# Pool pacing fills between row gathers in the two combine stages (`fetch_rows`/`combine1` and `gnn1`)

A Trainium2 kernel in raw Bass, reviewed for correctness before it was run.

## The reference

~~~python
import numpy as np
import jax
import jax.numpy as jnp
def _softmax(x, axis=-1):
    return jax.nn.softmax(x, axis=axis)
def _gelu(x):
    return jax.nn.gelu(x, approximate=True)
def _silu(x):
    return jax.nn.silu(x)
def _sigmoid(x):
    return jax.nn.sigmoid(x)
def _layernorm(x, axis=-1, eps=1e-05):
    m = jnp.mean(x, axis=axis, keepdims=True)
    v = jnp.var(x, axis=axis, keepdims=True)
    return (x - m) / jnp.sqrt(v + eps)
def _scatter_add(tgt, idx, src, axis=0):
    return tgt.at[idx].add(src)
def _segment_sum(src, seg, n):
    return jax.ops.segment_sum(src, seg, n)
kernel_name = 'mk_adj_ffn_d2_adj_r2_d70013'
def setup_inputs(seed: int=0):
    np.random.seed(seed)
    _w = jnp.asarray
    def _rec_inputs():
        import jax
        import jax.numpy as jnp
        _gk = jax.random.key(seed)
        x = -0.0003929 + 0.9999 * jax.random.normal(jax.random.fold_in(_gk, 1), (128, 64, 128), jnp.float32)
        _a = jax.random.bernoulli(jax.random.fold_in(_gk, 2), 0.125, (64, 64))
        _a = jnp.logical_or(_a, jnp.swapaxes(_a, -1, -2))
        _a = jnp.logical_or(_a, jnp.eye(64, dtype=bool))
        _af = _a.astype(jnp.float32)
        _d = jnp.maximum(_af.sum(-1), 1.0) ** (-0.5)
        _af = _af * _d[..., :, None] * _d[..., None, :]
        adj = _af
        return (x, adj)
    x, adj = _rec_inputs()
    def _L0_gnn_setup():
        import jax, jax.numpy as jnp
        import numpy as np
        B, N, D_IN, HID, D_OUT = (64, 512, 128, 128, 128)
        key = jax.random.key(seed)
        kf, ka, kw1, kw2 = jax.random.split(key, 4)
        features = jax.random.normal(kf, (B, N, D_IN), dtype=jnp.float32)
        A = jax.random.uniform(ka, (N, N), dtype=jnp.float32)
        A = 0.5 * (A + A.T)
        lim1 = float(np.sqrt(6.0 / (D_IN + HID)))
        lim2 = float(np.sqrt(6.0 / (HID + D_OUT)))
        W1 = jax.random.uniform(kw1, (D_IN, HID), minval=-lim1, maxval=lim1, dtype=jnp.float32)
        b1 = jnp.zeros((HID,), jnp.float32)
        W2 = jax.random.uniform(kw2, (HID, D_OUT), minval=-lim2, maxval=lim2, dtype=jnp.float32)
        b2 = jnp.zeros((D_OUT,), jnp.float32)
        return {'features': features, 'A': A, 'W1': W1, 'b1': b1, 'W2': W2, 'b2': b2}
    _L0_gnn_all = _L0_gnn_setup()
    _L0_gnn_in = {k: v for k, v in _L0_gnn_all.items() if k in ('W1', 'b1', 'W2', 'b2')}
    del _L0_gnn_all
    def _L0_ffn_setup():
        import jax, jax.numpy as jnp
        import numpy as np
        TOP_K = 2
        key = jax.random.key(seed)
        ks = jax.random.split(key, 4)
        B, L, D, H, E = (8, 2048, 128, 512, 8)
        s = 0.02
        return {'x': jax.random.normal(ks[0], (B, L, D), jnp.float32), 'Wg': jax.random.normal(ks[1], (D, E), jnp.float32) * s, 'bg': jnp.zeros((E,), jnp.float32), 'W1': jax.random.normal(ks[2], (E, D, H), jnp.float32) * s, 'b1': jnp.zeros((E, H), jnp.float32), 'W2': jax.random.normal(ks[3], (E, H, D), jnp.float32) * s, 'b2': jnp.zeros((E, D), jnp.float32)}
    _L0_ffn_all = _L0_ffn_setup()
    _L0_ffn_in = {k: v for k, v in _L0_ffn_all.items() if k in ('Wg', 'bg', 'W1', 'b1', 'W2', 'b2')}
    del _L0_ffn_all
    def _L1_gnn_setup():
        import jax, jax.numpy as jnp
        import numpy as np
        B, T, D, H = (64, 1024, 128, 128)
        MAX_SKIP = 4
        def _lstm_last(Wih, Whh, bih, bhh, xs):
            N, _, Hd = xs.shape
            bias = bih + bhh
            def step(carry, x_t):
                h, c = carry
                g = x_t @ Wih.T + h @ Whh.T + bias
                i, f, gg, o = jnp.split(g, 4, axis=-1)
                c = jax.nn.sigmoid(f) * c + jax.nn.sigmoid(i) * jnp.tanh(gg)
                h = jax.nn.sigmoid(o) * jnp.tanh(c)
                return ((h, c), None)
            init = (jnp.zeros((N, Hd), xs.dtype), jnp.zeros((N, Hd), xs.dtype))
            (h_last, _), _ = jax.lax.scan(step, init, jnp.swapaxes(xs, 0, 1))
            return h_last
        key = jax.random.key(seed)
        ks = jax.random.split(key, 8)
        s = 0.05
        x = jax.random.normal(ks[0], (B, T, D), jnp.float32)
        adj = jax.random.uniform(ks[1], (T, T), jnp.float32) / T
        Wg0 = jax.random.normal(ks[2], (D, H), jnp.float32) * s
        bg0 = jnp.zeros((H,), jnp.float32)
        Wg1 = jax.random.normal(ks[3], (H, H), jnp.float32) * s
        bg1 = jnp.zeros((H,), jnp.float32)
        Wih = jax.random.normal(ks[4], (MAX_SKIP, 4 * H, H), jnp.float32) * s
        Whh = jax.random.normal(ks[5], (MAX_SKIP, 4 * H, H), jnp.float32) * s
        bih = jax.random.normal(ks[6], (MAX_SKIP, 4 * H), jnp.float32) * s
        bhh = jax.random.normal(ks[7], (MAX_SKIP, 4 * H), jnp.float32) * s
        return dict(x=x, adj=adj, Wg0=Wg0, bg0=bg0, Wg1=Wg1, bg1=bg1, Wih=Wih, Whh=Whh, bih=bih, bhh=bhh)
    _L1_gnn_all = _L1_gnn_setup()
    _L1_gnn_in = {k: v for k, v in _L1_gnn_all.items() if k in ('Wg0', 'bg0', 'Wg1', 'bg1', 'Wih', 'Whh', 'bih', 'bhh')}
    del _L1_gnn_all
    def _L1_ffn_setup():
        import jax, jax.numpy as jnp
        import numpy as np
        C = 128
        HID = 512
        E = 8
        TEMP = 1.0
        key = jax.random.key(seed)
        ks = jax.random.split(key, 7)
        x = jax.random.normal(ks[0], (8, 8192, C), dtype=jnp.float32)
        W1 = jax.random.normal(ks[1], (C, HID), dtype=jnp.float32) * 0.02
        b1 = jnp.zeros((HID,), dtype=jnp.float32)
        Wg = jax.random.normal(ks[2], (HID, E), dtype=jnp.float32) * 0.02
        bg = jnp.zeros((E,), dtype=jnp.float32)
        Wd = jax.random.normal(ks[3], (E, HID, C), dtype=jnp.float32) * 0.02
        bd = jnp.zeros((E, C), dtype=jnp.float32)
        return {'x': x, 'W1': W1, 'b1': b1, 'Wg': Wg, 'bg': bg, 'Wd': Wd, 'bd': bd}
    _L1_ffn_all = _L1_ffn_setup()
    _L1_ffn_in = {k: v for k, v in _L1_ffn_all.items() if k in ('W1', 'b1', 'Wg', 'bg', 'Wd', 'bd')}
    del _L1_ffn_all
    return {'x': x, 'adj': adj, 'L0_gnn_W1': _L0_gnn_in['W1'], 'L0_gnn_b1': _L0_gnn_in['b1'], 'L0_gnn_W2': _L0_gnn_in['W2'], 'L0_gnn_b2': _L0_gnn_in['b2'], 'L0_ffn_Wg': _L0_ffn_in['Wg'], 'L0_ffn_bg': _L0_ffn_in['bg'], 'L0_ffn_W1': _L0_ffn_in['W1'], 'L0_ffn_b1': _L0_ffn_in['b1'], 'L0_ffn_W2': _L0_ffn_in['W2'], 'L0_ffn_b2': _L0_ffn_in['b2'], 'L1_gnn_Wg0': _L1_gnn_in['Wg0'], 'L1_gnn_bg0': _L1_gnn_in['bg0'], 'L1_gnn_Wg1': _L1_gnn_in['Wg1'], 'L1_gnn_bg1': _L1_gnn_in['bg1'], 'L1_gnn_Wih': _L1_gnn_in['Wih'], 'L1_gnn_Whh': _L1_gnn_in['Whh'], 'L1_gnn_bih': _L1_gnn_in['bih'], 'L1_gnn_bhh': _L1_gnn_in['bhh'], 'L1_ffn_W1': _L1_ffn_in['W1'], 'L1_ffn_b1': _L1_ffn_in['b1'], 'L1_ffn_Wg': _L1_ffn_in['Wg'], 'L1_ffn_bg': _L1_ffn_in['bg'], 'L1_ffn_Wd': _L1_ffn_in['Wd'], 'L1_ffn_bd': _L1_ffn_in['bd']}
def reference(x, adj, L0_gnn_W1, L0_gnn_b1, L0_gnn_W2, L0_gnn_b2, L0_ffn_Wg, L0_ffn_bg, L0_ffn_W1, L0_ffn_b1, L0_ffn_W2, L0_ffn_b2, L1_gnn_Wg0, L1_gnn_bg0, L1_gnn_Wg1, L1_gnn_bg1, L1_gnn_Wih, L1_gnn_Whh, L1_gnn_bih, L1_gnn_bhh, L1_ffn_W1, L1_ffn_b1, L1_ffn_Wg, L1_ffn_bg, L1_ffn_Wd, L1_ffn_bd):
    import jax
    import jax.numpy as jnp
    def _L0_gnn_ref(features, A, W1, b1, W2, b2):
        import jax, jax.numpy as jnp
        import numpy as np
        B, N, D_IN, HID, D_OUT = (64, 512, 128, 128, 128)
        deg = jnp.sum(A, axis=0) + jnp.sum(A, axis=1) - jnp.diagonal(A)
        d_inv_sqrt = jnp.where(deg > 0, jax.lax.rsqrt(deg), 0.0)
        L = jnp.diag(deg) - A
        L_norm = d_inv_sqrt[:, None] * L * d_inv_sqrt[None, :]
        _, U = jnp.linalg.eigh(L_norm)
        agg = jnp.einsum('mn,bnd->bmd', U.T, features)
        h = jax.nn.relu(agg @ W1 + b1)
        out = h @ W2 + b2
        return jnp.einsum('nm,bmd->bnd', U, out)
    def _L0_ffn_ref(x, Wg, bg, W1, b1, W2, b2):
        import jax, jax.numpy as jnp
        import numpy as np
        TOP_K = 2
        B, L, D = x.shape
        E = W1.shape[0]
        xf = x.reshape(-1, D)
        gate_logits = xf @ Wg + bg
        top_w, top_i = jax.lax.top_k(gate_logits, TOP_K)
        top_w = jax.nn.softmax(top_w, axis=-1)
        w_dense = jnp.sum(jax.nn.one_hot(top_i, E, dtype=xf.dtype) * top_w[..., None], axis=1)
        out = jnp.zeros_like(xf)
        for e in range(E):
            h = jax.nn.gelu(xf @ W1[e] + b1[e], approximate=False)
            out = out + w_dense[:, e:e + 1] * (h @ W2[e] + b2[e])
        return out.reshape(B, L, D)
    def _L1_gnn_ref(x, adj, Wg0, bg0, Wg1, bg1, Wih, Whh, bih, bhh):
        import jax, jax.numpy as jnp
        import numpy as np
        B, T, D, H = (64, 1024, 128, 128)
        MAX_SKIP = 4
        def _lstm_last(Wih, Whh, bih, bhh, xs):
            N, _, Hd = xs.shape
            bias = bih + bhh
            def step(carry, x_t):
                h, c = carry
                g = x_t @ Wih.T + h @ Whh.T + bias
                i, f, gg, o = jnp.split(g, 4, axis=-1)
                c = jax.nn.sigmoid(f) * c + jax.nn.sigmoid(i) * jnp.tanh(gg)
                h = jax.nn.sigmoid(o) * jnp.tanh(c)
                return ((h, c), None)
            init = (jnp.zeros((N, Hd), xs.dtype), jnp.zeros((N, Hd), xs.dtype))
            (h_last, _), _ = jax.lax.scan(step, init, jnp.swapaxes(xs, 0, 1))
            return h_last
        h = jax.nn.relu(jnp.einsum('ts,bsh->bth', adj, x @ Wg0 + bg0))
        h = jax.nn.relu(jnp.einsum('ts,bsh->bth', adj, h @ Wg1 + bg1))
        Bv, Tv, Hd = h.shape
        for p in range(1, MAX_SKIP + 1):
            nw = Tv // p
            wins = h[:, :nw * p, :].reshape(Bv * nw, p, Hd)
            last = _lstm_last(Wih[p - 1], Whh[p - 1], bih[p - 1], bhh[p - 1], wins)
            idx = jnp.arange(nw) * p + (p - 1)
            h = h.at[:, idx, :].set(last.reshape(Bv, nw, Hd))
        return h
    def _L1_ffn_ref(x, W1, b1, Wg, bg, Wd, bd):
        import jax, jax.numpy as jnp
        import numpy as np
        C = 128
        HID = 512
        E = 8
        TEMP = 1.0
        orig_shape = x.shape
        xf = x.reshape(-1, orig_shape[-1])
        H = jax.nn.gelu(xf @ W1 + b1, approximate=False)
        probs = jax.nn.softmax((H @ Wg + bg) / TEMP, axis=-1)
        assign = jnp.argmax(probs, axis=-1)
        out = jnp.zeros_like(xf)
        for e in range(Wd.shape[0]):
            y = H @ Wd[e] + bd[e]
            sel = (assign == e)[:, None]
            out = out + jnp.where(sel, probs[:, e:e + 1] * y, 0.0)
        return out.reshape(orig_shape)
    x = x + _L0_gnn_ref(_layernorm(x, axis=-1), adj, L0_gnn_W1, L0_gnn_b1, L0_gnn_W2, L0_gnn_b2)
    x = x + _L0_ffn_ref(_layernorm(x, axis=-1), L0_ffn_Wg, L0_ffn_bg, L0_ffn_W1, L0_ffn_b1, L0_ffn_W2, L0_ffn_b2)
    x = x + _L1_gnn_ref(_layernorm(x, axis=-1), adj, L1_gnn_Wg0, L1_gnn_bg0, L1_gnn_Wg1, L1_gnn_bg1, L1_gnn_Wih, L1_gnn_Whh, L1_gnn_bih, L1_gnn_bhh)
    x = x + _L1_ffn_ref(_layernorm(x, axis=-1), L1_ffn_W1, L1_ffn_b1, L1_ffn_Wg, L1_ffn_bg, L1_ffn_Wd, L1_ffn_bd)
    return x
_drawn_inputs = setup_inputs
def setup_inputs(seed=0):
    import zlib
    import numpy as np
    out = dict(_drawn_inputs(seed))
    spreads = {'L0_gnn_b1': (0.0, 0.1),
     'L0_gnn_b2': (0.0, 0.1),
     'L0_ffn_bg': (0.0, 0.1),
     'L0_ffn_b1': (0.0, 0.576),
     'L0_ffn_b2': (0.0, 0.1),
     'L1_gnn_bg0': (0.0, 0.8),
     'L1_gnn_bg1': (0.0, 0.8),
     'L1_ffn_b1': (0.0, 0.8),
     'L1_ffn_bg': (0.0, 0.543),
     'L1_ffn_bd': (0.0, 0.691)}
    factors = {'L1_gnn_Wg0': 8.0,
     'L1_gnn_Wg1': 8.0,
     'L1_gnn_Wih': 8.0,
     'L1_gnn_Whh': 8.0,
     'L1_gnn_bih': 3.488,
     'L1_gnn_bhh': 3.54,
     'L1_ffn_W1': 4.98,
     'L1_ffn_Wg': 4.887,
     'L1_ffn_Wd': 8.0}
    for name, (base, spread) in spreads.items():
        noise = np.random.default_rng([zlib.crc32(name.encode()), seed]).standard_normal(out[name].shape)
        drawn = base * np.exp(spread * noise) if base else spread * noise
        out[name] = jnp.asarray(drawn.astype(out[name].dtype))
    for name, factor in factors.items():
        out[name] = (out[name] * factor).astype(out[name].dtype)
    return out
~~~

## The kernel before

This version passed the check below.

Parts that the change does not touch are left out, as marked.

~~~python
from contextlib import ExitStack
import concourse.bass as bass
from concourse import mybir
F32 = mybir.dt.float32
I32 = mybir.dt.int32
BF16 = mybir.dt.bfloat16
ALU = mybir.AluOpType
ACT = mybir.ActivationFunctionType
AX = mybir.AxisListType
ds = bass.ds
P = 128
N = 64
D = 128
B = 128
TILES = B * N // P
GT = 4
GROUPS = TILES // GT
GC = GT * P
HID = 512
C = HID // P
E = 8
EPS = 1e-5
SKIPS = 4
GATES = 4
FETCHES = GT
SLOT_TILE = 2 * P
SLOTS0 = (2 * B * N + E * (SLOT_TILE - 1)) // SLOT_TILE * SLOT_TILE
SLOTS1 = -(-((B * N + E * (P - 1)) // P * P) // SLOT_TILE) * SLOT_TILE
CONSTS = 11 + E
IROW = max(SLOTS0 // P, P)
BIAS_ROWS = SKIPS * GATES + E * C + C + 1
STEPS = N - 2
HALF = N // 2
SECT = 64
PASSES = 3
LEAVES = (0, 10, 20, 27, HALF)
RANGE, MARGIN = 2.002, 1e-3
REACH = 3e-7
CLOSE = 3e-5
SEED = 1597463007.0
AHEAD = 8
TINY = 1e-30
NUDGE = 1e-15
HUGE = 1e12
STRETCH = 4.0
NOW = STEPS // 2
EARLY = (PASSES - 1) * (len(LEAVES) - 2)
AT_ROOT = GROUPS - 1
ORDER = (1, 0, 2, 3)
class Shared:
    pass
class Chain:
    def __init__(self, eng, sem):
        self.eng, self.sem, self.n = eng, sem, 0
    def __call__(self, ins):
        ins.then_inc(self.sem, 1)
        self.n += 1
        self.eng.wait_ge(self.sem, self.n)
    def put(self, ins):
        ins.then_inc(self.sem, 1)
        self.n += 1
        return self.n
    def need(self, n):
        if n:
            self.eng.wait_ge(self.sem, n)
    def reset(self):
        if self.n:
            self.eng.wait_ge(self.sem, self.n)
            self.eng.sem_inc(self.sem, -self.n)
        self.n = 0
def sweep(eng, step, last=GROUPS):
    for g in range(3):
        step(g, g % 2, g // 2)
    turns = (last - 4) // 2
    with eng.Fori(0, turns) as i:
        step(i * 2 + 3, 1, i + 1)
        step(i * 2 + 4, 0, i + 2)
    for g in range(2 * turns + 3, last + 1):
        step(g, g % 2, g // 2)
def dot(dve, junk, a, b, out):
    return dve.tensor_tensor_reduce(out=junk, in0=a, in1=b, scale=1.0, scalar=0.0, op0=ALU.mult, op1=ALU.add,
                                    accum_out=out)
def spectrum(nc, k, sem, A, loads, x_tok):
    with ExitStack() as own:
        def sb(name, shape, dtype=F32):
            return own.enter_context(nc.sbuf_tensor("h_" + name, shape, dtype))
        def col(name, rows=P):
            return sb(name, [rows, 1])[:, :]
        pivot, minus = sb("pivot", [P, P]), sb("minus", [P, N])
        M = sb("M", [N, P])
        x, xs, y, ny, q, v = (sb(n, [P, N]) for n in ("x", "xs", "y", "ny", "q", "v"))
        junk, junk_s, junk_x, junk_m, junk_h = (sb(n, [P, N]) for n in ("junk", "junk_s", "junk_x", "junk_m", "junk_h"))
        CB = sb("CB", [P, N])
        half_B, root = sb("half_B", [P, N]), sb("root", [P, N])
        deg, scale, offd = sb("deg", [P, N]), sb("scale", [P, N]), sb("offd", [N, N])
        s2, nrm, rnrm, t, rt, sg, nsg, ntau, xc, h2, nudge = (
            col(n) for n in "s2 nrm rnrm t rt sg nsg ntau xc h2 nudge".split())
        scratch = sb("scratch", [P, 2 * GT, D])
        xsc, yc, ntyc, mc = (col(n, N) for n in "xsc yc ntyc mc".split())
        DG, OFF, NE2 = (sb(n, [P, N]) for n in ("DG", "OFF", "NE2"))
        SGN, MAG = (sb(n, [N, N]) for n in ("SGN", "MAG"))
        room = (HALF + 1) * SECT
        minors = k.BIG[:, 4096:4096 + room].rearrange("p (n s) -> p n s", s=SECT)
        signs = k.BIG[:, 4096 + room:4096 + room + room // 2].bitcast(BF16).rearrange("p (n s) -> p n s", s=SECT)
        changes = sb("changes", [P, HALF + 1, SECT], BF16)
        reach = k.BIG[:, 4096 + SECT:4096 + room].rearrange("p (n s) -> p n s", s=HALF)
        both, upper_half, lower_half = (sb(n, [P, P], BF16) for n in ("both", "upper_half", "lower_half"))
        swap, below = sb("swap", [P, P]), sb("below", [P, P])
        diag2, coup2, need = sb("diag2", [P, HALF]), sb("coup2", [P, HALF]), sb("need", [P, N])
        step_t, trial, met, ratio, alike = (
            sb(n, [P, SECT]) for n in ("step_t", "trial", "met", "ratio", "alike"))
        order, fold, least, nlo, nwidth, hits, where = (
            col(n) for n in "order fold least nlo nwidth hits where".split())
        gmin, rn, nn, nrm2, ta, tb, tc, tt, left, big, dif, sign = (
            col(n, N) for n in "gmin rn nn nrm2 ta tb tc tt left big dif sign".split())
        DD, EE, PV, RV = (sb(n, [N, N, 2]) for n in ("DD", "EE", "PV", "RV"))
        G, at_r, mul_f, mul_b, zf, zb, z = (sb(n, [N, N]) for n in ("G", "at_r", "mul_f", "mul_b", "zf", "zb", "z"))
        YT, QT = sb("YT", [N, P]), sb("QT", [N, P])
        L0, U, LU, R = (sb(n, [N, N]) for n in ("L0", "U", "LU", "R"))
        UT2, E2 = sb("UT2", [N, P]), sb("E2", [N, P])
        rows, rows2 = sb("rows", [BIAS_ROWS, P]), sb("rows2", [SKIPS * GATES, P])
        ps, ident, ones, BDU, BDUT, BDAT = k.ps, k.ident, k.ones, k.BDU, k.BDUT, k.BDAT
        raw = [k.BIG[:, u * 2048:(u + 1) * 2048].rearrange("q (w d) -> q w d", d=P) for u in range(2)]
        (s_adj, s_rows, s_raw, s_x, s_const, s_pool, s_turned, s_turned_sb, s_offd, s_deg, s_square, s_rooted,
         s_matrix, s_row, s_length, s_inverse, s_ycol, s_half, s_sign, s_xs, s_xcol, s_beta, s_q, s_ntyc, s_scaled, s_xm, s_ym, s_mean, s_var, s_scale,
         s_std, s_z, s_za, s_tokens, s_tokens_sb, s_zw, s_zw_sb, s_diag, s_diag_row, s_vectors, s_qt, s_sides, s_product, s_placed, s_sum, s_rowsum,
         s_bias, s_turn, s_kept, s_minors, s_signs, s_changes, s_tail, s_counted, s_below, s_hits, s_first, s_lu, s_lu_sb, s_forms, s_ritz,
         s_ritz_row, s_factor, s_refined) = (sem("h_" + n) for n in (
             "adj rows raw x const pool turned turned_sb offd deg square rooted matrix row length inverse "
             "ycol half sign xs xcol beta q ntyc scaled xm ym mean var scale std z za tokens tokens_sb zw zw_sb diag diag_row "
             "vectors qt sides product placed sum rowsum bias turn kept minors signs changes tail counted below hits first lu lu_sb forms ritz ritz_row "
             "factor refined").split())
        ch, s_load = k.ch, k.s_load
        block = own.enter_context(nc.Block())
        @block.sync
        def _(sp):
            for h in range(2):
                sp.dma_start(A[:, h * N:(h + 1) * N], loads["adj"]).then_inc(s_adj, 16)
            for q in range(4):
                r = slice(q * TILES // 4, (q + 1) * TILES // 4)
                sp.dma_start(k.X[:, r, :], x_tok[:, r, :]).then_inc(s_x, 16)
            for dst, src in loads["rows"](rows, rows2):
                sp.dma_start(dst, src).then_inc(s_rows, 16)
            for dst, src in loads["raw"](raw):
                sp.dma_start(dst, src).then_inc(s_raw, 16)
            sp.wait_ge(s_const, CONSTS)
            for dst, src in loads["rest"]:
                sp.dma_start(dst, src).then_inc(s_load, 16)
            sp.wait_ge(s_load, 16 * len(loads["rest"]))
        @block.gpsimd
        def _(pool):
# ... lines 152 to 309 left out
        def _(pe):
# ... lines 311 to 351 left out
            def token_rows(g):
# ... lines 353 to 358 left out
                last.then_inc(s_zw, 1)
            pe.wait_ge(s_load, 16 * len(loads["rest"]))
            pe.wait_ge(s_kept, 1 + 2 * SKIPS)
            for turn in range(PASSES):
# ... lines 363 to 405 left out
        def _(dve):
# ... lines 407 to 447 left out
            def reflect(i):
                r, rest, at = slice(i + 1, N), slice(i + 2, N), slice(i + 1, i + 2)
                dve.wait_ge(s_rooted, i + 2)
                link(dve.reciprocal(rnrm, nrm))
# ... lines 452 to 462 left out
                dve.wait_ge(s_scaled, i + 1)
                stt(out=x[:, rest], in0=ny[:, rest], scalar=h2, in1=q[:, rest],
                    op0=ALU.mult, op1=ALU.add).then_inc(s_row, 1)
                dve.wait_ge(s_ym, i + 1)
# ... lines 467 to 469 left out
                dve.wait_ge(s_row, i + 2)
                dot(dve, junk_x[:, rest], x[:, rest], ident[:, rest], xc).then_inc(s_xcol, 1)
                link.need(got_M)
                link(dot(dve, junk_m[0:N, r], M[:, r], y[0:N, r], mc))
# ... lines 474 to 699 left out
def layer_gnn0(nc, k, sem):
    s_stats, mixed, h_ready, dn_done, o_ready, back_done, added = (
        sem("a_" + n) for n in "stats mixed h dn o back added".split())
    MIX, DN, BACK = k.ps[0:2], k.ps[2:4], k.ps[4:6]
    with ExitStack() as own:
        O = [own.enter_context(nc.sbuf_tensor(f"a_O{u}", [P, GC], F32)) for u in range(2)]
        HT = [own.enter_context(nc.sbuf_tensor(f"a_H{u}", [P, GC], F32)) for u in range(2)]
# ... lines 707 to 778 left out
def gate0(nc, k, sem, z):
# ... lines 780 to 784 left out
    TR, GA = [k.ps[0], k.ps[1]], [k.ps[2], k.ps[3]]
    with ExitStack() as own:
        m1 = own.enter_context(nc.sbuf_tensor("b_m1", [P, TILES], F32))
        m2 = own.enter_context(nc.sbuf_tensor("b_m2", [P, TILES], F32))
        ex = own.enter_context(nc.sbuf_tensor("b_ex", [P, TILES], F32))
        tm = own.enter_context(nc.sbuf_tensor("b_tm", [P, TILES, E], F32))
# ... lines 791 to 860 left out
def gate1(nc, k, sem, z):
# ... lines 862 to 864 left out
    TR, UP, SC, GA = k.ps[0:2], k.ps[2:6], k.ps[6], k.ps[7]
    with ExitStack() as own:
        H = [own.enter_context(nc.sbuf_tensor(f"j_H{u}", [P, C, GC], F32)) for u in range(2)]
        sc = own.enter_context(nc.sbuf_tensor("j_sc", [P, GC], F32))
        sel = own.enter_context(nc.sbuf_tensor("j_sel", [P, E], F32))
        m = own.enter_context(nc.sbuf_tensor("j_m", [P, TILES], F32))
        tm = own.enter_context(nc.sbuf_tensor("j_tm", [P, TILES, E], F32))
# ... lines 872 to 962 left out
def route(nc, k, sem, tag, choices, slots, block):
    marks, counted, oh_ready, ab_ready, oh_used, listed, placed = (
        sem(f"{tag}_{n}") for n in "marks counted oh ab used listed placed".split())
    n = len(choices)
    cols_, tiles = slots // P, slots // block
    most = B * N // block
    RANK, TOT, LIST, SEATS = k.ps[0], k.ps[1], k.ps[2], k.ps[3]
    s_kept = sem(f"{tag}_kept")
    DEEP = 4
    with ExitStack() as own:
        def mine(name, shape, dtype=F32):
            return own.enter_context(nc.sbuf_tensor(f"{tag}_{name}", shape, dtype))
# ... lines 975 to 1072 left out
def experts(nc, k, sem, tag, z, y, slots, w_up_all, w_up, w_dn, b_up, b_dn):
    w_ready, turned, turned_sb, up, gelu, dn, y_ready, copied = (
        sem(f"{tag}_{n}") for n in "w turned turned_sb up gelu dn y copied".split())
    fetched, stored = ([sem(f"{tag}_{n}{u}") for u in range(2)] for n in ("fetched", "stored"))
    TR, UP, Y = k.ps[0:2], [k.ps[2:4], k.ps[4:6]], k.ps[6:8]
    NT, HALVES = slots // SLOT_TILE, SLOT_TILE // P
    yt = rows_of_tiles(y)
    with ExitStack() as own:
        def mine(name, shape, dtype=F32):
            return [own.enter_context(nc.sbuf_tensor(f"{tag}_{name}{u}", shape, dtype)) for u in range(2)]
        idx = [mine(f"idx{h}_", [P, 1], I32) for h in range(HALVES)]
        Z, ZT, ys = mine("Z", [P, HALVES, P]), mine("ZT", [P, SLOT_TILE]), mine("ys", [P, HALVES, D])
        H = mine("H", [P, C, SLOT_TILE])
        w1, b1 = mine("w1", [P, HID]), mine("b1", [P, C])
        block = own.enter_context(nc.Block())
        @block.gpsimd
        def _(pool):
            def step(t, u, r):
                if isinstance(t, int) and t == NT:
                    return
                if not (isinstance(t, int) and t < 2):
                    pool.wait_ge(turned, t - 1)
                for h in range(HALVES):
                    pool.tensor_copy(idx[h][u][:, :], k.sitter[:, ds(t * HALVES + h, 1)]).then_inc(copied, 1)
                pool.wait_ge(copied, HALVES)
                pool.sem_inc(copied, -HALVES)
                for h in range(HALVES):
                    pool.indirect_dma_start(Z[u][:, h, :], None, z,
                                            bass.IndirectOffsetOnAxis(ap=idx[h][u][:, 0:1], axis=0)
                                            ).then_inc(fetched[u], 16)
            sweep(pool, step, NT)
        @block.vector
        def _(dve):
            def copy_weights(t, u, wait):
                e = dve.value_load(k.expert[0:1, ds(t, 1)], min_val=0, max_val=E - 1)
                if wait:
                    dve.wait_ge(gelu, (t - 1) * C)
                dve.tensor_copy(b1[u][:, :], b_up[:, ds(e * C, C)])
                dve.tensor_copy(w1[u][:, :], w_up[:, :, :].rearrange("p e h -> p (e h)")[:, ds(e * HID, HID)]
                                ).then_inc(w_ready, 1)
            def step(t, u, r):
                first = isinstance(t, int) and t == 0
                if w_up is not None:
                    if first:
                        copy_weights(0, 0, False)
                    if not (isinstance(t, int) and t >= NT - 1):
                        copy_weights(t + 1, 1 - u, not first)
                if not first:
                    v, before = 1 - u, r - 1 + u
                    b2 = b_dn[:, :, :].rearrange("p e d -> p (e d)")
                    kinds = 1 if w_up is not None else HALVES
                    es = [dve.value_load(k.expert[0:1, ds(t * kinds + (h - kinds), 1)], min_val=0, max_val=E - 1)
                          for h in range(kinds)]
                    dve.wait_ge(dn, t)
                    if not (isinstance(before, int) and before < 1):
                        dve.wait_ge(stored[v], before * 16)
                    wide = HALVES // kinds
                    for h in range(kinds):
                        last = dve.tensor_tensor(ys[v][:, h * wide:(h + 1) * wide, :],
                                                 Y[v][:, h * wide * D:(h + 1) * wide * D].rearrange("p (h d) -> p h d", d=D),
                                                 b2[:, None, ds(es[h] * D, D)].to_broadcast([P, wide, D]), ALU.add)
                    last.then_inc(y_ready, 1)
            sweep(dve, step, NT)
        @block.scalar
        def _(act):
            def turn_out(t, u):
                act.wait_ge(turned, t + 1)
                act.activation(ZT[u][:, :], TR[u][:, 0:SLOT_TILE], ACT.Copy).then_inc(turned_sb, 1)
            def step(t, u, r):
                if isinstance(t, int) and t == NT:
                    return
                if isinstance(t, int) and t == 0:
                    turn_out(0, 0)
                for c in range(C):
                    if c % 2 == 0:
                        act.wait_ge(up, t * C + (c + 2))
                    if c == 0 and not (isinstance(t, int) and t < 2):
                        act.wait_ge(dn, t - 1)
                    act.activation(H[u][:, c, :], UP[u][c // 2][:, c % 2 * SLOT_TILE:(c % 2 + 1) * SLOT_TILE],
                                   ACT.Gelu, bias=(b1[u] if w_up is not None else b_up)[:, c:c + 1]).then_inc(gelu, 1)
                if not (isinstance(t, int) and t == NT - 1):
                    turn_out(t + 1, 1 - u)
            sweep(act, step, NT)
        @block.tensor
        def _(pe):
            def turn(t, u, r):
                pe.wait_ge(fetched[u], (r + 1) * (16 * HALVES))
                if not (isinstance(t, int) and t < 2):
                    pe.wait_ge(turned_sb, t - 1)
                for h in range(HALVES):
                    last = pe.transpose(TR[u][:, h * P:(h + 1) * P], Z[u][:, h, :], k.ident[:, :])
                last.then_inc(turned, 1)
            def step(t, u, r):
                first, end = isinstance(t, int) and t == 0, isinstance(t, int) and t == NT
                v = 1 - u
                if first:
                    turn(0, 0, 0)
                if not end:
                    pe.wait_ge(turned_sb, t + 1)
                    if w_up is not None:
                        pe.wait_ge(w_ready, t + 1)
                    if not (isinstance(t, int) and t < 2):
                        pe.wait_ge(gelu, (t - 1) * C)
                    for c in range(C):
                        pe.matmul(UP[u][c // 2][:, c % 2 * SLOT_TILE:(c % 2 + 1) * SLOT_TILE],
                                  (w1[u] if w_up is not None else w_up_all)[:, c * P:(c + 1) * P], ZT[u][:, :],
                                  start=True, stop=True).then_inc(up, 1)
                if not (isinstance(t, int) and t >= NT - 1):
                    turn(t + 1, v, r + u)
                if not first:
                    kinds = 1 if w_up is not None else HALVES
                    es = [pe.value_load(k.expert[0:1, ds(t * kinds + (h - kinds), 1)], min_val=0, max_val=E - 1)
                          for h in range(kinds)]
                    pe.wait_ge(gelu, t * C)
                    if not (isinstance(t, int) and t < 3):
                        pe.wait_ge(y_ready, t - 2)
                    w2 = w_dn[:, :, :, :].rearrange("p e c d -> p (e c d)")
                    for h in range(HALVES):
                        for c in range(C):
                            last = pe.matmul(Y[v][:, h * D:(h + 1) * D], H[v][:, c, h * P:(h + 1) * P],
                                             w2[:, ds(es[h % kinds] * (C * D) + c * D, D)], start=(c == 0), stop=(c == C - 1))
                    last.then_inc(dn, 1)
            sweep(pe, step, NT)
        @block.sync
        def _(sp):
            def step(t, u, r):
                if isinstance(t, int) and t == NT:
                    return
                sp.wait_ge(y_ready, t + 1)
                sp.dma_start(yt[:, ds(t * HALVES, HALVES), :], ys[u][:, :, :]).then_inc(stored[u], 16)
            sweep(sp, step, NT)
            sp.wait_ge(stored[0], 16 * ((NT + 1) // 2))
            sp.wait_ge(stored[1], 16 * (NT // 2))
def fetch_rows(pool, k, y, Y, fetched, used, tile_of, turns):
    for n in range(turns):
        b = n % FETCHES
        if n >= FETCHES:
            pool.wait_ge(used, n + 1 - FETCHES)
        for f in range(2):
            t, c = tile_of(n, f)
            pool.indirect_dma_start(Y[b][f][:, :], None, y,
                                    bass.IndirectOffsetOnAxis(ap=k.seat[c][:, t:t + 1], axis=0)
                                    ).then_inc(fetched[b], 16)
def combine1(nc, k, sem, y, out_tok):
    used, s_out = (sem(f"v_{n}") for n in "used out".split())
    fetched = [sem(f"v_fetched{b}") for b in range(FETCHES)]
    STEPS_ = TILES // 2
    with ExitStack() as own:
        Y = [[own.enter_context(nc.sbuf_tensor(f"v_Y{u}{f}", [P, D], F32)) for f in range(2)] for u in range(FETCHES)]
        block = own.enter_context(nc.Block())
        @block.gpsimd
        def _(pool):
            fetch_rows(pool, k, y, Y, fetched, used, lambda s, f: (s * 2 + f, 0), STEPS_)
        @block.vector
        def _(dve):
            with dve.Fori(0, STEPS_ // FETCHES) as i:
                for b in range(FETCHES):
                    dve.wait_ge(fetched[b], i * 32 + 32)
                    for f in range(2):
                        t = i * (2 * FETCHES) + (2 * b + f)
                        xt = k.X[:, ds(t, 1), :].rearrange("p a d -> p (a d)")
                        last = dve.scalar_tensor_tensor(out=xt, in0=Y[b][f][:, :], scalar=k.W1[:, ds(t, 1)],
                                                        in1=xt, op0=ALU.mult, op1=ALU.add)
                    last.then_inc(used, 1)
        @block.sync
        def _(sp):
            with sp.Fori(0, STEPS_) as s:
                sp.wait_ge(used, s + 1)
                sp.dma_start(out_tok[:, ds(s * 2, 2), :], k.X[:, ds(s * 2, 2), :]).then_inc(s_out, 16)
            sp.wait_ge(s_out, 16 * STEPS_)
def inverse_root(dve, link, k, v, out, bits, half, t):
    link(dve.tensor_scalar(bits.bitcast(I32), v.bitcast(I32), 1, None, ALU.logical_shift_right))
    link.put(dve.tensor_scalar(half, v, -0.5, None, ALU.mult))
    link(dve.tensor_scalar(out.bitcast(I32), bits.bitcast(I32), -1.0, SEED, ALU.mult, ALU.add))
    for _ in range(3):
        link(dve.tensor_tensor(t, out, half, ALU.mult))
        link(dve.tensor_tensor(t, t, out, ALU.mult))
        link(dve.scalar_tensor_tensor(out=out, in0=t, scalar=1.5, in1=out, op0=ALU.add, op1=ALU.mult))
def gnn1(nc, k, sem, y):
    (scaled, z_ready, mixed, mixed_sb, up, h_ready, dn, o_ready, mix2, h2, used, fed, gated, cell, tanh_c, hid) = (
        sem("d_" + n) for n in
        "scaled z mixed mixed_sb up h dn o mix2 h2 used fed gated cell tanhc hid".split())
    fetched = [sem(f"d_fetched{b}") for b in range(AHEAD)]
    MIX, UP, DN, MIX2, GATE = [k.ps[0], k.ps[7]], k.ps[1], k.ps[2], k.ps[3], k.ps[4:7]
    USED = [0, 2, 3]
    with ExitStack() as own:
        def pair(name):
            return [own.enter_context(nc.sbuf_tensor(f"d_{name}{u}", [P, GC], F32)) for u in range(2)]
        Y = [[own.enter_context(nc.sbuf_tensor(f"d_Y{b}{f}", [P, D], F32)) for f in range(2)] for b in range(AHEAD)]
        O, HT, HS, gi, gg, go, cs, tcs = (pair(n) for n in "O H HS gi gg go cs tc".split())
        gates = {0: gi, 2: gg, 3: go}
        bits, half, root = (own.enter_context(nc.sbuf_tensor(f"d_{n}", [P, GT], F32)) for n in ("bits", "half", "root"))
        block = own.enter_context(nc.Block())
        @block.gpsimd
        def _(pool):
            for n in range(TILES):
                b = n % AHEAD
                if n >= AHEAD:
                    pool.wait_ge(used, n + 1 - AHEAD)
                for f in range(2):
                    pool.indirect_dma_start(Y[b][f][:, :], None, y,
                                            bass.IndirectOffsetOnAxis(ap=k.seat[f][:, n:n + 1], axis=0)
                                            ).then_inc(fetched[b], 16)
        @block.vector
        def _(dve):
            link = Chain(dve, k.ch)
            tt_, ts_, stt = dve.tensor_tensor, dve.tensor_scalar, dve.scalar_tensor_tensor
            def combine(n):
                b = n % AHEAD
                dve.wait_ge(fetched[b], 32 * (n // AHEAD + 1))
                link(stt(out=k.X[:, n, :], in0=Y[b][0][:, :], scalar=k.W1[:, n:n + 1], in1=k.X[:, n, :],
                         op0=ALU.mult, op1=ALU.add))
                stt(out=k.X[:, n, :], in0=Y[b][1][:, :], scalar=k.W2[:, n:n + 1], in1=k.X[:, n, :],
                    op0=ALU.mult, op1=ALU.add).then_inc(used, 1)
            def stats(n):
                dve.wait_ge(used, n + 1)
                link.put(dve.bn_stats(k.st6[:, n, :], k.X[:, n, :]))
            def scale(g):
                r = slice(g * GT, (g + 1) * GT)
                me, ve, mo, vo = (k.st6[:, r, n] for n in (1, 2, 4, 5))
                link.need(link.n)
                got_even = link.put(tt_(k.ga[:, :], me, mo, ALU.subtract))
                got_both = link.put(tt_(k.gb[:, :], ve, vo, ALU.add))
                link.put(tt_(k.gm[:, :], me, mo, ALU.add))
                link.need(got_both)
                got_sum = link.put(ts_(k.gb[:, :], k.gb[:, :], 1.0 / D, EPS, ALU.mult, ALU.add))
                link.need(got_even)
                link(tt_(k.ga[:, :], k.ga[:, :], k.ga[:, :], ALU.mult))
                link.need(got_sum)
                link(stt(out=k.ga[:, :], in0=k.ga[:, :], scalar=0.25, in1=k.gb[:, :], op0=ALU.mult, op1=ALU.add))
                inverse_root(dve, link, k, k.ga[:, :], k.rstd[:, r], bits[:, :], half[:, :], root[:, :])
                stt(out=k.mean[:, r], in0=k.gm[:, :], scalar=-0.5, in1=k.rstd[:, r],
                    op0=ALU.mult, op1=ALU.mult).then_inc(scaled, 1)
            def add_bias(g):
                u = g % 2
                dve.wait_ge(dn, g + 1)
                if g >= 2:
                    dve.wait_ge(mix2, g - 1)
                tt_(O[u][:, :].rearrange("p (t d) -> p t d", d=D), DN[:, :].rearrange("p (t d) -> p t d", d=D),
                    k.b_g1b[:, None, :].to_broadcast([P, GT, D]), ALU.add).then_inc(o_ready, 1)
            def new_cell(g):
                u = g % 2
                dve.wait_ge(gated, g + 1)
                if g >= 2:
                    dve.wait_ge(tanh_c, g - 1)
                tt_(cs[u][:, :], gi[u][:, :], gg[u][:, :], ALU.mult).then_inc(cell, 1)
            def new_state(g):
                u = g % 2
                dve.wait_ge(tanh_c, g + 1)
                tt_(sequences(k.BIG, g).rearrange("h t b -> h b t"), go[u][:, :].rearrange("h (b t) -> h b t", t=N),
                    tcs[u][:, :].rearrange("h (b t) -> h b t", t=N), ALU.mult).then_inc(hid, 1)
            for g in range(GROUPS + 3):
                for j in range(GT):
                    if g < GROUPS:
                        combine(g * GT + j)
                        stats(g * GT + j)
                    if j == 0 and g >= 3:
                        new_state(g - 3)
                if g < GROUPS:
                    scale(g)
                if 1 <= g <= GROUPS:
                    add_bias(g - 1)
                if 2 <= g <= GROUPS + 1:
                    new_cell(g - 2)
            link.reset()
            dve.wait_ge(hid, GROUPS)
        @block.scalar
        def _(act):
            def normalized(g):
                u = g % 2
                act.wait_ge(scaled, g + 1)
                if g >= 2:
                    act.wait_ge(mixed, g - 1)
                for j in range(GT):
                    n = g * GT + j
                    last = act.activation(k.ZB[u][:, j * P:(j + 1) * P], k.X[:, n, :], ACT.Identity,
                                          bias=k.mean[:, n:n + 1], scale=k.rstd[:, n:n + 1])
                last.then_inc(z_ready, 1)
            def gate(g):
                u = g % 2
                act.wait_ge(fed, g + 1)
                if g >= 2:
                    act.wait_ge(hid, g - 1)
                for n, j in enumerate(USED):
                    last = act.activation(gates[j][u][:, :], GATE[n][:, :], ACT.Tanh if j == 2 else ACT.Sigmoid,
                                          bias=k.b_lstm[:, j:j + 1])
                last.then_inc(gated, 1)
            normalized(0)
            for g in range(GROUPS + 1):
                u = g % 2
                if g < GROUPS:
                    act.wait_ge(mixed, g + 1)
                    if g >= 2:
                        act.wait_ge(up, g - 1)
                    act.activation(k.ZS[u][:, :], MIX[u][:, :], ACT.Copy).then_inc(mixed_sb, 1)
                if g >= 1:
                    act.wait_ge(mix2, g)
                    if g >= 3:
                        act.wait_ge(fed, g - 2)
                    act.activation(HS[1 - u][:, :], MIX2[:, :], ACT.Relu).then_inc(h2, 1)
                if g < GROUPS:
                    act.wait_ge(up, g + 1)
                    if g >= 2:
                        act.wait_ge(dn, g - 1)
                    act.activation(HT[u][:, :], UP[:, :], ACT.Relu).then_inc(h_ready, 1)
                if g < GROUPS - 1:
                    normalized(g + 1)
                if g >= 1:
                    gate(g - 1)
                    act.wait_ge(cell, g)
                    act.activation(tcs[1 - u][:, :], cs[1 - u][:, :], ACT.Tanh).then_inc(tanh_c, 1)
        @block.tensor
        def _(pe):
            for g in range(GROUPS + 1):
                u = g % 2
                if g < GROUPS:
                    pe.wait_ge(z_ready, g + 1)
                    if g >= 2:
                        pe.wait_ge(mixed_sb, g - 1)
                    for j in range(GT):
                        c = slice(j * P, (j + 1) * P)
                        last = pe.matmul(MIX[u][:, c], k.ZB[u][:, c], k.BDAT[:, :], start=True, stop=True)
                    last.then_inc(mixed, 1)
                if g >= 1:
# ... lines 1397 to 1428 left out
def lstm(nc, k, sem):
    fed, gate, gated, cell, tanh_c, hid = (sem("e_" + n) for n in "fed gate gated cell tanhc hid".split())
    with ExitStack() as own:
        def own_sb(name):
            return [own.enter_context(nc.sbuf_tensor(f"e_{name}{u}", [P, GC], F32)) for u in range(2)]
# ... lines 1434 to 1576 left out
def gnn_ffn_kernel(nc, x, adj, g0_W1, g0_b1, g0_W2, g0_b2, f0_Wg, f0_bg, f0_W1, f0_b1, f0_W2, f0_b2,
# ... lines 1578 to 1580 left out
    with ExitStack() as ctx:
        def sb(name, shape, dtype=F32):
            return ctx.enter_context(nc.sbuf_tensor(name, shape, dtype))
        def sem(name):
            return ctx.enter_context(nc.semaphore(name))
        ps = [ctx.enter_context(nc.psum_tensor(f"ps{i}", [P, GC], F32)) for i in range(8)]
        X = sb("X", [P, TILES, D])
        BIG = sb("BIG", [P, B * N])
# ... lines 1589 to 1592 left out
        k.w_gate0 = sb("w_gate0", [P, E])
        k.w_up0 = sb("w_up0", [P, E, HID])
        k.w_dn0 = sb("w_dn0", [P, E, C, D])
        k.w_up1 = sb("w_up1", [P, HID])
# ... lines 1597 to 1634 left out
        A = sb("A", [N, P])
# ... lines 1636 to 1638 left out
        up0 = f0_W1.rearrange("e d h -> d e h")
        rest = [(k.w_g0[:, 0, :], g0_W1), (k.w_g0[:, 1, :], g0_W2), (k.b_g0dn[:, :], everywhere(g0_b2)),
                (k.w_gate0[:, :], f0_Wg), (k.b_gate0[:, :], everywhere(f0_bg)),
                (k.w_up0[:, :, :], up0),
                (k.w_g1[:, 0, :], g1_W0), (k.w_g1[:, 1, :], g1_W1),
                (k.b_g1a[:, :], g1_b0.rearrange("(o d) -> o d", o=1)), (k.b_g1b[:, :], everywhere(g1_b1)),
                (k.w_up1[:, :], f1_W1), (k.w_gate1[:, :, 0:E], f1_Wg.rearrange("(c p) e -> p c e", p=P)),
                (k.b_gate1[:, :], everywhere(f1_bg))]
        rest += [(k.w_dn0[:, e, :, :], f0_W2[e].rearrange("(c p) d -> p c d", p=P)) for e in range(E)]
        rest += [(k.w_dn1[:, e, :, :], f1_Wd[e].rearrange("(c p) d -> p c d", p=P)) for e in range(E)]
        rest += [(buf[:, :, :].rearrange("p e d -> p (e d)"), everywhere(b.rearrange("e d -> (e d)")))
                 for buf, b in ((k.b_dn0, f0_b2), (k.b_dn1, f1_bd))]
        def rows_of(rows, rows2):
# ... lines 1652 to 1661 left out
        def early_sem(name):
            early.append(nc.alloc_semaphore(name=name))
            return early[-1]
        spectrum(nc, k, early_sem, A, {"adj": adj, "rows": rows_of, "raw": raw_of, "rest": rest}, x_tok)
        nc.clear_and_free_semaphores(early)
        nc.all_engine_barrier()
        z0, z1 = (nc.dram_tensor(f"z{u}", (B * N, D), F32, kind="Internal").ap() for u in range(2))
        y0 = nc.dram_tensor("y0", (SLOTS0, D), F32, kind="Internal").ap()
        y1 = nc.dram_tensor("y1", (SLOTS1, D), F32, kind="Internal").ap()
        layer_gnn0(nc, k, sem)
        gate0(nc, k, sem, z0)
        route(nc, k, sem, "r", [k.K1, k.K2], SLOTS0, SLOT_TILE)
        experts(nc, k, sem, "c", z0, y0, SLOTS0, None, k.w_up0, k.w_dn0, k.b_up0, k.b_dn0)
        gnn1(nc, k, sem, y0)
        lstm(nc, k, sem)
# ... lines 1677 to 1681 left out
_INS = ['x', 'adj', 'L0_gnn_W1', 'L0_gnn_b1', 'L0_gnn_W2', 'L0_gnn_b2', 'L0_ffn_Wg', 'L0_ffn_bg', 'L0_ffn_W1',
# ... lines 1683 to 1685 left out
_OUTS = [((128, 64, 128), 'float32')]
def kernel(**inputs):
# ... lines 1688 to 1693 left out
    for name in _INS:
        a = _np.ascontiguousarray(inputs[name])
        arrays[f"in_{name}_dram"] = a
        args.append(nc.dram_tensor(f"in_{name}_dram", a.shape, _mybir.dt.from_np(a.dtype), kind="ExternalInput").ap())
    for i, (shape, dtype) in enumerate(_OUTS):
        dt = _mybir.dt.from_np(_np.dtype(dtype))
        args.append(nc.dram_tensor(f"out_{i}_dram", shape, dt, kind="ExternalOutput").ap())
# ... lines 1701 to 1704 left out
~~~

## The change

The change spaces out the indirect gathers that the Pool queue issues in `combine1` and `gnn1`. After each pair of gathers, Pool zeroes a 256-column strip, so that it pauses before it issues the next pair. The strip is taken from `k.w_up0`, the first expert layer's up weights, which are no longer needed at that point, so no further SBUF is allocated. The results are meant to stay the same; only the pacing of the gathers changes.

~~~diff
--- before.py
+++ after.py
@@ -22,8 +22,9 @@
 EPS = 1e-5
 SKIPS = 4
 GATES = 4
 FETCHES = GT
+REST = 256
 SLOT_TILE = 2 * P
 SLOTS0 = (2 * B * N + E * (SLOT_TILE - 1)) // SLOT_TILE * SLOT_TILE
 SLOTS1 = -(-((B * N + E * (P - 1)) // P * P) // SLOT_TILE) * SLOT_TILE
 CONSTS = 11 + E
@@ -1202,9 +1203,9 @@
                 sp.dma_start(yt[:, ds(t * HALVES, HALVES), :], ys[u][:, :, :]).then_inc(stored[u], 16)
             sweep(sp, step, NT)
             sp.wait_ge(stored[0], 16 * ((NT + 1) // 2))
             sp.wait_ge(stored[1], 16 * (NT // 2))
-def fetch_rows(pool, k, y, Y, fetched, used, tile_of, turns):
+def fetch_rows(pool, k, y, Y, fetched, used, tile_of, turns, rest):
     for n in range(turns):
         b = n % FETCHES
         if n >= FETCHES:
             pool.wait_ge(used, n + 1 - FETCHES)
@@ -1212,18 +1213,20 @@
             t, c = tile_of(n, f)
             pool.indirect_dma_start(Y[b][f][:, :], None, y,
                                     bass.IndirectOffsetOnAxis(ap=k.seat[c][:, t:t + 1], axis=0)
                                     ).then_inc(fetched[b], 16)
+        pool.memset(rest, 0.0)
 def combine1(nc, k, sem, y, out_tok):
     used, s_out = (sem(f"v_{n}") for n in "used out".split())
     fetched = [sem(f"v_fetched{b}") for b in range(FETCHES)]
     STEPS_ = TILES // 2
     with ExitStack() as own:
         Y = [[own.enter_context(nc.sbuf_tensor(f"v_Y{u}{f}", [P, D], F32)) for f in range(2)] for u in range(FETCHES)]
+        rest = k.w_up0[:, 0, 0:REST]
         block = own.enter_context(nc.Block())
         @block.gpsimd
         def _(pool):
-            fetch_rows(pool, k, y, Y, fetched, used, lambda s, f: (s * 2 + f, 0), STEPS_)
+            fetch_rows(pool, k, y, Y, fetched, used, lambda s, f: (s * 2 + f, 0), STEPS_, rest)
         @block.vector
         def _(dve):
             with dve.Fori(0, STEPS_ // FETCHES) as i:
                 for b in range(FETCHES):
@@ -1260,8 +1263,9 @@
             return [own.enter_context(nc.sbuf_tensor(f"d_{name}{u}", [P, GC], F32)) for u in range(2)]
         Y = [[own.enter_context(nc.sbuf_tensor(f"d_Y{b}{f}", [P, D], F32)) for f in range(2)] for b in range(AHEAD)]
         O, HT, HS, gi, gg, go, cs, tcs = (pair(n) for n in "O H HS gi gg go cs tc".split())
         gates = {0: gi, 2: gg, 3: go}
+        rest = k.w_up0[:, 0, 0:REST]
         bits, half, root = (own.enter_context(nc.sbuf_tensor(f"d_{n}", [P, GT], F32)) for n in ("bits", "half", "root"))
         block = own.enter_context(nc.Block())
         @block.gpsimd
         def _(pool):
@@ -1272,8 +1276,9 @@
                 for f in range(2):
                     pool.indirect_dma_start(Y[b][f][:, :], None, y,
                                             bass.IndirectOffsetOnAxis(ap=k.seat[f][:, n:n + 1], axis=0)
                                             ).then_inc(fetched[b], 16)
+                pool.memset(rest, 0.0)
         @block.vector
         def _(dve):
             link = Chain(dve, k.ch)
             tt_, ts_, stt = dve.tensor_tensor, dve.tensor_scalar, dve.scalar_tensor_tensor
~~~

## The check

The check is the build for the chip, then a run in the instruction-level simulator with its race detector on. The run must end, and the outputs must be finite and agree with the reference within bounds. The ways it can end:

A. it passes
B. a data race: two accesses to the same memory (SBUF, PSUM or DRAM) that nothing orders, a PSUM bank conflict among them
C. a semaphore race: a wait that different increments can meet, or an increment or clear that is not ordered with a wait and can change what the wait sees
D. deadlock or hang: instructions wait on each other for ever, whether the build finds the cycle, the simulator stops, or the run times out
E. NaN or inf turns up in an output or on the way
F. wrong values: finite, but they differ from the reference by more than the check allows
G. a read of memory that was never written or still holds another tile's data, or an access out of bounds
H. the build refuses the kernel: no space, an operand or instruction that the hardware rules do not allow, or a check of the builder such as low-precision accumulation
I. the chip stops the program with an error

## The review, before the run

**What is new.** Each turn now ends in `pool.memset(rest, 0.0)` with `rest = k.w_up0[:, 0, 0:REST]`. There are 64 such memsets in `gnn1` (`TILES` = 64) and 32 in `combine1` (`STEPS_` = 32). None carries a `then_inc`.

**Is `w_up0` dead?** It is loaded by `rest` in `spectrum`, and `sp.wait_ge(s_load, 16 * len(loads["rest"]))` covers that load. Its only visible reader is `copy_weights` in the first `experts` call, whose `w_up` argument is `k.w_up0`. The second expert layer has its own `k.w_up1`. `gnn1` comes after the "c" experts, and `combine1` is later still. No visible later read exists, so the zeros cannot change values.

**Against the DVE reads in `experts`.** `gnn1` opens a new `Block`. Its `d_*` buffers reuse SBUF freed by `experts`, and the earlier version passed, so the block boundary must order the engines. The first memset is therefore behind the last `copy_weights`.

**Shape and rules.** `w_up0` is `[P, E, HID]` = `[128, 8, 512]`. The slice is 128 × 256 fp32, unit step, inside expert 0's 512 columns and in SBUF. Pool may memset it. No space is added.

**Signature.** `fetch_rows` gains `rest`, and the visible caller in `combine1` passes it. `gnn1` has its own loop. An unseen caller would fail at build, but none is likely.

**Semaphores.** Nothing new increments or waits. `fetched[b]` still gets 32 per turn. DVE still waits for `32 * (n // AHEAD + 1)` in `gnn1` and `i * 32 + 32` in `combine1`. `used` still releases Pool at `n + 1 - AHEAD` and `n + 1 - FETCHES`. No cycle arises, because the memset waits for nothing.

**Y buffers.** The gather of turn n into `Y[b]` still waits for `used` from turn n − 8 or n − 4. The memset touches none of these bytes, nor `k.seat`, which the gathers read.

**The strip against itself.** This is the place that deserves the least trust. Every memset writes the same 1 KiB per partition, and nothing waits for the previous one to complete.

In `gnn1`, turns 0 to 7 have no wait at all on Pool: memset, two DMA issues, memset. In `combine1` the same holds for turns 0 to 3. From turn 8 (or 4) the wait on `used` refers to DVE work fed by DMA completions of an older turn. Those DMAs were issued before that turn's memset, so their completion does not attest it. Even then the newest memset stays uncovered.

On silicon this looks harmless. The Trainium skill's "GPSIMD Engine Reference" gives each core its own 16 partitions, so the same core rewrites the same bytes with the same zeros. It also says that completion gates only what waits on an instruction's semaphore and does not hold back the next Pool instruction. A detector that wants completion before the next overlapping write would report write after write.

The surrounding code behaves as if such a rule applied. `Chain` waits on the engine's own increments. In `reflect`, two neighbouring DVE dots write to separate `junk_x` and `junk_m`, although their contents are never used. One junk buffer would do if overlapping writes of one engine were free. Matmul accumulation on PE does write the same PSUM without waits, but that may be a special case. No visible ACT, DVE or Pool code rewrites the same SBUF bytes without an intervening wait. The new memset is the first to do so.

**Numerics and uninitialised reads.** Nothing reads the strip afterwards, and all values are finite zeros.

The doubt is whether program order on Pool alone is accepted as ordering for two writes. No line of the kernel supplies anything stronger.

Chances: A 0.42, B 0.50, C 0.01, D 0.01, E 0.005, F 0.02, G 0.01, H 0.02, I 0.005.

Forecast: B

## The result

The version failed with a data race.

~~~text
RaceCondition: Single-core race (core 0)
WRITE(w_up0) without proper synchronization with prior op WRITE(w_up0) which is Pool instruction #747, but this WRITE is only synchronized with Pool instructions through #744.
Prior Instruction I-8233 :  PL Memset out=[dt.float32@w_up0_set:[[4096, 128], [1, 256]]] mode=Const constant=0 
Current Instruction I-8240 :  PL Memset out=[dt.float32@w_up0_set:[[4096, 128], [1, 256]]] mode=Const constant=0 
~~~

## The repair

A later version passed the same check. Against the failing version:

~~~diff
--- before.py
+++ after.py
@@ -1198,40 +1198,41 @@
         def _(sp):
             def step(t, u, r):
                 if isinstance(t, int) and t == NT:
                     return
                 sp.wait_ge(y_ready, t + 1)
                 sp.dma_start(yt[:, ds(t * HALVES, HALVES), :], ys[u][:, :, :]).then_inc(stored[u], 16)
             sweep(sp, step, NT)
             sp.wait_ge(stored[0], 16 * ((NT + 1) // 2))
             sp.wait_ge(stored[1], 16 * (NT // 2))
-def fetch_rows(pool, k, y, Y, fetched, used, tile_of, turns, rest):
+def fetch_rows(pool, k, y, Y, fetched, used, tile_of, turns, rest, rested):
     for n in range(turns):
         b = n % FETCHES
         if n >= FETCHES:
             pool.wait_ge(used, n + 1 - FETCHES)
         for f in range(2):
             t, c = tile_of(n, f)
             pool.indirect_dma_start(Y[b][f][:, :], None, y,
                                     bass.IndirectOffsetOnAxis(ap=k.seat[c][:, t:t + 1], axis=0)
                                     ).then_inc(fetched[b], 16)
-        pool.memset(rest, 0.0)
+        pool.memset(rest, 0.0).then_inc(rested, 1)
+        pool.wait_ge(rested, n + 1)
 def combine1(nc, k, sem, y, out_tok):
-    used, s_out = (sem(f"v_{n}") for n in "used out".split())
+    used, s_out, rested = (sem(f"v_{n}") for n in "used out rested".split())
     fetched = [sem(f"v_fetched{b}") for b in range(FETCHES)]
     STEPS_ = TILES // 2
     with ExitStack() as own:
         Y = [[own.enter_context(nc.sbuf_tensor(f"v_Y{u}{f}", [P, D], F32)) for f in range(2)] for u in range(FETCHES)]
         rest = k.w_up0[:, 0, 0:REST]
         block = own.enter_context(nc.Block())
         @block.gpsimd
         def _(pool):
-            fetch_rows(pool, k, y, Y, fetched, used, lambda s, f: (s * 2 + f, 0), STEPS_, rest)
+            fetch_rows(pool, k, y, Y, fetched, used, lambda s, f: (s * 2 + f, 0), STEPS_, rest, rested)
         @block.vector
         def _(dve):
             with dve.Fori(0, STEPS_ // FETCHES) as i:
                 for b in range(FETCHES):
                     dve.wait_ge(fetched[b], i * 32 + 32)
                     for f in range(2):
                         t = i * (2 * FETCHES) + (2 * b + f)
                         xt = k.X[:, ds(t, 1), :].rearrange("p a d -> p (a d)")
                         last = dve.scalar_tensor_tensor(out=xt, in0=Y[b][f][:, :], scalar=k.W1[:, ds(t, 1)],
@@ -1250,18 +1251,19 @@
     for _ in range(3):
         link(dve.tensor_tensor(t, out, half, ALU.mult))
         link(dve.tensor_tensor(t, t, out, ALU.mult))
         link(dve.scalar_tensor_tensor(out=out, in0=t, scalar=1.5, in1=out, op0=ALU.add, op1=ALU.mult))
 def gnn1(nc, k, sem, y):
     (scaled, z_ready, mixed, mixed_sb, up, h_ready, dn, o_ready, mix2, h2, used, fed, gated, cell, tanh_c, hid) = (
         sem("d_" + n) for n in
         "scaled z mixed mixed_sb up h dn o mix2 h2 used fed gated cell tanhc hid".split())
     fetched = [sem(f"d_fetched{b}") for b in range(AHEAD)]
+    rested = sem("d_rested")
     MIX, UP, DN, MIX2, GATE = [k.ps[0], k.ps[7]], k.ps[1], k.ps[2], k.ps[3], k.ps[4:7]
     USED = [0, 2, 3]
     with ExitStack() as own:
         def pair(name):
             return [own.enter_context(nc.sbuf_tensor(f"d_{name}{u}", [P, GC], F32)) for u in range(2)]
         Y = [[own.enter_context(nc.sbuf_tensor(f"d_Y{b}{f}", [P, D], F32)) for f in range(2)] for b in range(AHEAD)]
         O, HT, HS, gi, gg, go, cs, tcs = (pair(n) for n in "O H HS gi gg go cs tc".split())
         gates = {0: gi, 2: gg, 3: go}
         rest = k.w_up0[:, 0, 0:REST]
@@ -1271,19 +1273,20 @@
         def _(pool):
             for n in range(TILES):
                 b = n % AHEAD
                 if n >= AHEAD:
                     pool.wait_ge(used, n + 1 - AHEAD)
                 for f in range(2):
                     pool.indirect_dma_start(Y[b][f][:, :], None, y,
                                             bass.IndirectOffsetOnAxis(ap=k.seat[f][:, n:n + 1], axis=0)
                                             ).then_inc(fetched[b], 16)
-                pool.memset(rest, 0.0)
+                pool.memset(rest, 0.0).then_inc(rested, 1)
+                pool.wait_ge(rested, n + 1)
         @block.vector
         def _(dve):
             link = Chain(dve, k.ch)
             tt_, ts_, stt = dve.tensor_tensor, dve.tensor_scalar, dve.scalar_tensor_tensor
             def combine(n):
                 b = n % AHEAD
                 dve.wait_ge(fetched[b], 32 * (n // AHEAD + 1))
                 link(stt(out=k.X[:, n, :], in0=Y[b][0][:, :], scalar=k.W1[:, n:n + 1], in1=k.X[:, n, :],
                          op0=ALU.mult, op1=ALU.add))
~~~

## Which parts matter

Each of these was run through the same check:

- only the part of the repair at lines 1259 to 1259 (from `MIX, UP, DN, MIX2, GATE = [k.ps[0], k.ps[7]], k.ps[1], k.ps[2], k.ps[3`) of the failing version: failed with a data race, as before
- the repair without its part at lines 1280 to 1280 (from `pool.memset(rest, 0.0)`) of the failing version: failed with a data race, as before

## Why

**The fault.** The lines that cause it are `rest = k.w_up0[:, 0, 0:REST]` and `pool.memset(rest, 0.0)` at the end of every turn. Every turn zeroes the same 128 × 256 fp32 elements. The memset carries no `then_inc`, so no wait in either loop can be met by its completion.

The message names exactly this pair. Both instructions are `PL Memset` with `out=[dt.float32@w_up0_set:[[4096, 128], [1, 256]]]`. The partition step of 4096 is `E * HID` = 8 × 512, one row of `w_up0`, and 256 is `REST`. The earlier write is Pool instruction #747. The later one is "only synchronized with Pool instructions through #744". The detector therefore does not count Pool's program order as ordering two overlapping Pool writes. It asks for a wait that covers the completion of the earlier one.

**Why no existing wait covers it.** In `gnn1` the only wait in Pool's loop is `pool.wait_ge(used, n + 1 - AHEAD)`, with `AHEAD` = 8. Turns 0 to 7 skip it, so the first eight memsets have no wait between them.

From turn 8 on, the wait asks for the DVE combine of turn n − 8. That combine waits on `fetched[b]`, which only the gathers increment. Nothing in the chain is raised by a memset, and the memset of turn n − 1 was issued after those gathers. `combine1` has the same shape with `FETCHES` = 4.

**What the repair does.** In `gnn1`, `pool.memset(rest, 0.0).then_inc(rested, 1)` ties an increment to the memset's completion, and `pool.wait_ge(rested, n + 1)` holds Pool until it has arrived. After turn n exactly n + 1 increments have been made, so the wait can be met only when the memset of turn n is done. The next write to the strip then follows a completed one. This is a real ordering, so it cures the race and does not merely silence the report.

`rested = sem("d_rested")` supplies the semaphore and orders nothing by itself. The run with only that part failed with a data race, as before.

The run with everything except the `gnn1` memset lines also failed with a data race. That run already had the repaired `fetch_rows` and `combine1`, so the `gnn1` memset races by itself and this repair needs its two lines.

The `fetch_rows` and `combine1` hunks apply the same increment and wait to the other loop. The new parameter `rested` and the added name in `"used out rested"` are only plumbing for it. By the same reading `combine1` would be reported once `gnn1` is repaired, but the repair without those hunks was not run.

**What is not settled.** The message does not say which stage or which turn the reported pair belongs to. `gnn1` comes before the final combine, which fits a first report there. Other repairs were not run, such as the same increment with the wait placed just before the next memset. Two alternating strips without a wait would only move the question to the memset two turns earlier.

## On a chip

Probably only the checker objects. The Trainium skill's "GPSIMD Engine Reference" says each Pool core works on its own 16 partitions and may start the next instruction before other cores finish, so by that page each core rewrites its own part of the strip. By the code both writes put the same zeros in the same bytes and no visible line reads them afterwards; no chip run is shown.

## The review in hindsight

The forecast was right and for the right reason. The deciding step was the section on the strip against itself: "Every memset writes the same 1 KiB per partition, and nothing waits for the previous one to complete." It then checked whether an older wait could stand in. Turns 0 to 7 of `gnn1` have none, and the later wait on `used` rests on gather completions that say nothing of a memset. The message reports precisely that gap, with the later memset synchronized only through an earlier Pool instruction.

The second useful step was to read the surrounding code for the rule it obeys. The review noticed that `Chain` waits on the engine's own increments, and that two dots in `reflect` use separate `junk_x` and `junk_m` although no visible line uses either content. That evidence made it likely that program order on one engine does not count, which the lines of the memset alone could not show.

The split of 0.50 against 0.42 reflected that one open question about the detector. The counts themselves left no ordering to find.

## What to carry to other kernels

When a loop gains an instruction whose output nobody reads, still treat that output as a buffer: ask what orders each write with the previous write of the same bytes. Here the detector did not accept program order on one Pool queue; the repair that passed put an increment on the write and a wait for it before the next one. A wait on a neighbouring DMA's or another engine's semaphore helps only if its chain includes the completion of the write in question. When the same pattern is put in two loops, check both: with one loop repaired, the check still failed on the other.
